# A change to a kernel

A Trainium2 kernel in raw Bass. Each change is traced through the code before it is run; then its result is given, and at the end why.

## The inputs

The reference program's inputs, by name, type and shape:

~~~text
L0_attn_x: float32 [8, 512, 256]
L0_attn_qw: float32 [256, 256]
L0_attn_qb: float32 [256]
L0_attn_kw: float32 [256, 256]
L0_attn_vw: float32 [256, 256]
L0_attn_vb: float32 [256]
L0_attn_ow: float32 [256, 256]
L0_attn_ob: float32 [256]
L0_attn_lna_w: float32 [256]
L0_attn_lnb_w: float32 [256]
L0_attn_lnc_w: float32 [16]
L0_attn_lnd_w: float32 [16]
L0_attn_lqw: float32 [16, 16]
L0_attn_lqb: float32 [16]
L0_attn_lkw: float32 [16, 16]
L0_attn_lkb: float32 [16]
L0_attn_lvw: float32 [16, 16]
L0_attn_lvb: float32 [16]
L0_ffn_router_weight: float32 [32, 256]
L0_ffn_router_bias: float32 [32]
L0_ffn_gate_w: float32 [32, 128, 256]
L0_ffn_up_w: float32 [32, 128, 256]
L0_ffn_down_w: float32 [32, 256, 128]
L0_ffn_shared_gate_w: float32 [256, 256]
L0_ffn_shared_up_w: float32 [256, 256]
L0_ffn_shared_down_w: float32 [256, 256]
~~~

## The kernel

This version passes the check below. Parts that the changes do not touch are left out, as marked.

~~~python
from contextlib import ExitStack
import numpy as np
import concourse.bass as bass
from concourse import mybir
F32 = mybir.dt.float32
BF16 = mybir.dt.bfloat16
I32 = mybir.dt.int32
U16 = mybir.dt.uint16
U32 = mybir.dt.uint32
ALU = mybir.AluOpType
ACT = mybir.ActivationFunctionType
AX = mybir.AxisListType
P = 128
BATCH, CTX, D = 8, 512, 256
HEADS, HD = 16, 16
ROWS = 16
TOKENS = BATCH * CTX
TT = TOKENS // P
REST = (CTX - ROWS) // ROWS
E, I, TOPK = 32, 128, 4
GROUPS, GSIZE, TOPG = 4, 8, 2
PAIRS = TOKENS * TOPK
KC = D // P
EPS = 1e-5
MASKED = -1e30
ITERATIONS = 3
DIFF_LIMIT, DIFF_FACTOR = 0.01, 0.1
ROUTE_SCALE = 2.5
SLOT_TILES = 160
assert (PAIRS + E * (P - 1)) // P <= SLOT_TILES
GROUPS_OF_TILES = [(1, 9), (9, 17), (17, 25), (25, 32)]
POOL_GROUPS = [2, 3]
OUT_GROUPS = [(0, 1), (1, 9), (9, 17), (17, 25), (25, 28), (28, 30), (30, 32)]
LOADS = 8
CODE = 0x800
HOTS = 8
HOTBUFS = 4
CODED = 5
N_MASKS = 20
N_CONSTS = 26
STEPS = 12
WEIGHT_PARTS = 2 * TOPK + 2
SHARED_AT = [10, 11]
EXPERTS_AT = [s for s in range(STEPS) if s not in SHARED_AT]
NEXP = len(EXPERTS_AT)
BODIES = SLOT_TILES // NEXP
FIXED = BODIES - 2
LATE = TT - FIXED
SUMS_FIRST = 8
LATE_NAMED = 5
RING = 5
LAG = 3
EIDS = 12
assert LATE % 2 == 0 and NEXP == 2 * RING
ATT_STEPS = 4 + 6 * ITERATIONS - 1 + 3
LOGIT_STEPS = [4 + 6 * it + 2 for it in range(ITERATIONS)]
TILES_AT = [0, 0, 8, 8, 8, 7] + [0] * (ATT_STEPS - 6)
ROUTED_AT = 5
assert sum(TILES_AT) == TT - 1 and TILES_AT[ROUTED_AT]
ROOTS = [1, 1, GROUPS_OF_TILES[0], GROUPS_OF_TILES[1], HEADS, GROUPS_OF_TILES[2], GROUPS_OF_TILES[3],
         *[HEADS] * ITERATIONS, 1]
ROW_PARTS = [("lna", D), ("lnb", D), ("ob", D), ("lqb", HD), ("lkb", HD), ("lvb", HD), ("lnc", HD),
             ("lnd", HD), ("bias", E)]
ROW_AT = {}
for _name, _n in ROW_PARTS:
    ROW_AT[_name] = (sum(n for _, n in ROW_PARTS[:len(ROW_AT)]), _n)
ROW_LEN = sum(n for _, n in ROW_PARTS)
def wait_count(eng, sem, body, per_body, offset, loop_from=1):
    if isinstance(body, int):
        count = body * per_body + offset
        if per_body == STEPS:
            count -= max(0, body - FIXED) * (STEPS - NEXP)
        if count > 0:
            eng.wait_ge(sem, count)
    else:
        assert loop_from * per_body + offset > 0
        eng.wait_ge(sem, body * per_body + offset)
def used_parts(eng, slots, part):
    for body in range(FIXED, BODIES):
        with eng.If(slots > body * NEXP * P):
            part(body)
def late_loop(eng, parts, first):
    def turn_of(turn):
        for i in range(2):
            for part, offset in parts:
                if not isinstance(turn, int) or 0 <= 2 * turn + i + offset < LATE:
                    part(turn, i + offset)
# ... lines 88 to 94 left out
def build_program(nc, x, qkvo, gate_up, down, sh_gate_up, sh_down, router, rows, cols, local, out,
                  tokens_dram, pairs_dram):
    ctx = ExitStack()
    with ctx:
        def sb(name, shape, dt=F32):
            return ctx.enter_context(nc.sbuf_tensor(name, shape, dt))
        def sem(name):
            return ctx.enter_context(nc.semaphore(name))
        two_banks = [ctx.enter_context(nc.psum_tensor(f"two_banks{i}", [P, 2, 512], F32)) for i in range(4)]
        bank = [two_banks[i // 2][:, i % 2, :] for i in range(8)]
# ... lines 105 to 113 left out
        ident = sb("ident", [P, P])
# ... lines 115 to 125 left out
        eids = sb("eids", [1, BODIES, EIDS], I32)
        def row(name):
            a, n = ROW_AT[name]
            return row_sb[:, a:a + n]
# ... lines 130 to 132 left out
        def piece(k, n=1):
            return scratch[:, k * TT * E:(k + n) * TT * E]
# ... lines 135 to 150 left out
        loopb = sb("loopb", [P, 22 * D])
        def lb(k, n=1):
            return loopb[:, k * D:(k + n) * D]
# ... lines 154 to 192 left out
        blockw = lb(0, 3).rearrange("p (m h d) -> p m h d", m=6, d=HD)[:, 0:3]
        at_a, at_b, at_c = lb(3), lb(4), lb(5)
        at_d = lb(6)
        inT = lb(7, 2).rearrange("p (m c t) -> p m c t", m=2, c=KC)
        q_cur = lb(9).rearrange("p (c t) -> p c t", c=KC)
        at_T = lb(10).rearrange("p (c t) -> p c t", c=KC)
        att_out = lb(11, 3).rearrange("p (i n) -> p i n", i=3)
        prob = lb(14, 2)
        probT = lb(16, 2).rearrange("p (j t) -> p j t", j=4)
        keys = att_mem[:, 8 * D:16 * D].rearrange("p (c h t) -> p c h t", c=KC, t=P)
        vals = lb(18, 4).rearrange("p (g n) -> p g n", g=4)
        hst = sb("hst", [P, 6, HEADS])
        dsum = sb("dsum", [P, 4])
        stop_i = sb("stop_i", [P, 1], I32)
        ones_f = lb(0, 3)[:, 4 * P:5 * P]
        att_x_in = sem("att_x_in")
        x_in = [sem(f"x_in{g}") for g in range(len(GROUPS_OF_TILES))]
# ... lines 210 to 213 left out
        bias_added = sem("bias_added")
        var_ready = sem("var_ready")
        rstd_ready = sem("rstd_ready")
        norm_ready = sem("norm_ready")
        xn_ready = sem("xn_ready")
        xn_turned = sem("xn_turned")
        xnT_ready = sem("xnT_ready")
        logits_done = sem("logits_done")
        tok_stored = [sem(f"tok_stored{s}") for s in range(4)]
        att_ready = sem("att_ready")
        att_pe = sem("att_pe")
        att_exp = sem("att_exp")
        dve_seq = sem("dve_seq")
        pool_seq = sem("pool_seq")
        scores_done = sem("scores_done")
        hot_ready = sem("hot_ready")
        counts_done = sem("counts_done")
        places_ready = sem("places_ready")
        places_hot = sem("places_hot")
        pairs_hot = sem("pairs_hot")
        pairs_used = sem("pairs_used")
        rows_hot = sem("rows_hot")
        pairs_coded = sem("pairs_coded")
        codes_kept = sem("codes_kept")
        ecol_ready = sem("ecol_ready")
# ... lines 239 to 263 left out
        late_hid = sem("late_hid")
        late_hturned = sem("late_hturned")
        late_hT = sem("late_hT")
        late_down = sem("late_down")
        late_y = sem("late_y")
        late_added = sem("late_added")
        pairs_in = [sem(f"pairs_in{s}") for s in range(LOADS)]
        added = sem("added")
        tile_summed = sem("tile_summed")
        stored = sem("stored")
        turn_ps = [bank[0][:, 0:D].rearrange("p (c t) -> p c t", c=KC),
                   bank[1][:, 0:D].rearrange("p (c t) -> p c t", c=KC)]
        logit_ps = [bank[2], bank[3]]
        att_ps = bank[4:8]
        x_rest = x[:, ROWS:CTX, :].rearrange("b (q j) d -> b q (j d)", j=REST)
        out_rest = out[:, ROWS:CTX, :].rearrange("b (q j) d -> b q (j d)", j=REST)
        tok_tiles = tokens_dram.rearrange("(p t) d -> p t d", t=TT)
        pair_tiles = pairs_dram.rearrange("(p t k) d -> p t (k d)", t=TT, k=TOPK)
        tile_order = list(range(1, TT)) + [0]
        block = ctx.enter_context(nc.Block())
        @block.sync
        def _(sp):
            sp.dma_start(x_sb[:, 0, :], x[:, 0:ROWS, :]).then_inc(att_x_in, 16)
            sp.dma_start(row_sb[:, :], rows.to_broadcast([P, ROW_LEN])).then_inc(small_in, 16)
            sp.dma_start(rt_w[:, :, :], router).then_inc(small_in, 16)
            for g, (a, b) in enumerate(GROUPS_OF_TILES):
# ... lines 290 to 318 left out
            def store(a, b):
                if b == 1:
                    sp.dma_start(out[:, 0:ROWS, :], x_sb[:, 0, :]).then_inc(stored, 16)
                else:
                    sp.dma_start(out_rest[:, :, (a - 1) * D:(b - 1) * D],
                                 x_sb[:, a:b, :].rearrange("p j d -> p (j d)")).then_inc(stored, 16)
# ... lines 325 to 340 left out
            def const(ins):
                made[0] += 1
                ins.then_inc(consts_made, 1)
                pool.wait_ge(consts_made, made[0])
# ... lines 345 to 349 left out
            def inverse_root(what):
                rstds[0] += 1
                pool.wait_ge(var_ready, rstds[0])
                if what == HEADS:
                    pool.tensor_tensor(hst[:, 3, :], hst[:, 2, :], half[:, 0:HEADS], ALU.pow).then_inc(rstd_ready, 1)
                else:
                    a, b = (0, 1) if what == 1 else what
                    pool.tensor_tensor(rstd[:, a:b], var_e[:, a:b], half[:, a:b], ALU.pow).then_inc(rstd_ready, 1)
# ... lines 358 to 405 left out
            def gather(k, index):
                pool.indirect_dma_start(out=xg[:, k, :], out_offset=None, in_=tokens_dram,
                                        in_offset=bass.IndirectOffsetOnAxis(ap=index, axis=0)
                                        ).then_inc(gathered[k], 16)
            for k in range(RING):
                gather(k, tok_at[:, k:k + 1])
            def wait_before_dma(sem_, body, per_body, offset):
                wait_count(pool, sem_, body, per_body, offset)
                if not isinstance(body, int):
                    pool.sem_inc(pool_seq, 1)
            def scatter_rows(u, index):
                pool.indirect_dma_start(out=pairs_dram, out_offset=bass.IndirectOffsetOnAxis(ap=index, axis=0),
                                        in_=yb[u], in_offset=None, bounds_check=PAIRS - 1,
                                        oob_is_err=False).then_inc(scattered[u], 16)
            def scatter(body, u):
                back, column = divmod(u, NEXP)
                if column % RING == 0:
                    wait_before_dma(pairs_staged, body, 2, 2 * back + column // RING + 1)
                wait_before_dma(y_ready, body, STEPS, back * STEPS + EXPERTS_AT[column] + 1)
                scatter_rows(column, stage_s[:, column:column + 1])
            def body_of(body, first, last):
                for u, step in enumerate(EXPERTS_AT):
                    k = u % RING
                    if k == 0:
                        wait_before_dma(tokens_staged, body, 2, 1 + u // RING)
                    if not (last and u >= NEXP - RING):
                        wait_before_dma(x_turned, body, STEPS, step + 1)
                        gather(k, stage_g[:, u:u + 1])
                    if not (first and u < LAG):
                        scatter(body, u - LAG)
# ... lines 436 to 458 left out
            def late_input(turn, i):
                if isinstance(turn, int) and 2 * turn + i < LATE_NAMED:
                    return
                wait_count(pool, late_turned, turn, 2, i - 1, 2)
                src = late_x[:, 2 * turn + i, :] if isinstance(turn, int) else (
                    late_x[:, bass.ds(turn * 2 + i, 1), :].rearrange("p a d -> p (a d)"))
                pool.tensor_copy(xs[:, i % 2, :], src).then_inc(late_ready, 1)
            def late_gating(turn, i):
                wait_count(pool, late_gated, turn, 2, i + 1, 2)
                wait_count(pool, late_hturned, turn, 2, i - 1, 2)
                pool.tensor_tensor(late_h[:, i % 2], late_silu[:, i % 2], late_up[:, i % 2], ALU.mult
                                   ).then_inc(late_hid, 1)
            def late_add(turn, i):
                wait_count(pool, late_y, turn, 2, i + 1, 2)
                if isinstance(turn, int):
                    xt = x_sb[:, TT - LATE + 2 * turn + i, :]
                else:
                    xt = x_sb[:, bass.ds(turn * 2 + (TT - LATE + i), 1), :].rearrange("p a d -> p (a d)")
                pool.tensor_tensor(xt, xt, late_out[i % 2], ALU.add).then_inc(late_added, 1)
# ... lines 478 to 481 left out
        def _(act):
# ... lines 483 to 485 left out
            def normalise(n, t):
                if n >= 4:
                    act.wait_ge(tok_stored[n % 4], 16 * (n // 4))
                    act.wait_ge(xn_turned, n - 3)
                act.activation(xn[:, n % 4, :], x_sb[:, t, :], ACT.Identity, bias=shift[:, t:t + 1],
                               scale=rstd[:, t:t + 1]).then_inc(xn_ready, 1)
            def keep_turned(n):
                act.wait_ge(xn_turned, n + 1)
                if n >= 2:
                    act.wait_ge(logits_done, n - 1)
                act.activation(xnT[:, n % 2], turn_ps[n % 2], ACT.Copy).then_inc(xnT_ready, 1)
            def scores(a, b):
                for h in range(2):
                    lo, hi = max(a, 16 * h), min(b, 16 * h + 16)
                    if lo < hi:
                        act.activation(sc3[:, lo:hi, :], logit_ps[h][:, (lo - 16 * h) * E:(hi - 16 * h) * E]
                                       .rearrange("p (t e) -> p t e", e=E), ACT.Sigmoid).then_inc(scores_done, 1)
            def load_table(function):
                act.activation(table_out[:, :], half[:, 0:1], function)
            act.wait_ge(consts_made, 1)
            n = exps = 0
            for step, tiles in enumerate(TILES_AT):
# ... lines 508 to 525 left out
                if step + 1 in LOGIT_STEPS:
                    act.wait_ge(att_pe, step + 1)
                    act.activation(at_T[:, :, :].rearrange("p c t -> p (c t)"), att_ps[1][:, 0:D], ACT.Copy
                                   ).then_inc(att_ready, 1)
                if step - 1 in LOGIT_STEPS:
                    act.wait_ge(att_pe, step + 1)
                    act.activation(probT[:, :, :].rearrange("p j t -> p (j t)"), att_ps[3][:, :], ACT.Copy
                                   ).then_inc(att_ready, 1)
# ... lines 534 to 542 left out
            def code_pairs(i):
                for b in range(HOTBUFS):
                    act.wait_ge(rows_hot, i * HOTBUFS + b + 1)
                    for h in range(CODED):
                        if isinstance(i, int):
                            scale = code_f[:, b * HOTS + h:b * HOTS + h + 1]
                        else:
                            scale = code_f[:, bass.ds(i * (HOTBUFS * HOTS) + (b * HOTS + h), 1)]
                        ins = act.activation(hotr[b][:, :, h], hotr[b][:, :, h], ACT.Copy, scale=scale)
                    ins.then_inc(pairs_coded, 1)
# ... lines 553 to 555 left out
            def keep_x(body, step):
                wait_count(act, x_turned, body, STEPS, step + 1)
                wait_count(act, gu_done, body, STEPS, step - 1)
                act.activation(xT[:, step % 2], turn_ps[step % 2], ACT.Copy).then_inc(xT_ready, 1)
            def gate(body, step):
                wait_count(act, gu_done, body, STEPS, step + 1)
                wait_count(act, hid_ready, body, STEPS, step - 1)
                act.activation(silu[:, step % 2], bank[2 + step % 2][:, 0:I], ACT.Silu).then_inc(silu_done, 1)
            def stage_tokens(body, h):
                for k in range(RING):
                    wait_count(act, gathered[k], body, 16 * 2, 16 * h if not isinstance(body, int) or body else 0)
                at, first = h * RING, body * NEXP + h * RING
                act.activation(stage_g[:, at:at + RING], tok_at[:, bass.ds(first + RING, RING)], ACT.Copy
                               ).then_inc(tokens_staged, 1)
            def stage_pairs(body, h):
                for k in range(RING):
                    wait_count(act, scattered[h * RING + k], body, 16, 0)
                at, first = h * RING, body * NEXP + h * RING
                act.activation(stage_s[:, at:at + RING], pair_at[:, bass.ds(first, RING)], ACT.Copy
                               ).then_inc(pairs_staged, 1)
            def part(body):
                keep_x(body, 0)
                keep_x(body, 1)
                for step in range(NEXP):
                    gate(body, step)
                    if step + 2 < NEXP:
                        keep_x(body, step + 2)
                through(body)
            def through(body):
                for written in (xT_ready, silu_done):
                    wait_count(act, written, body + 1, STEPS, 0)
            def body_of(body, last):
                for step in range(STEPS):
                    gate(body, step)
                    if not (last and step + 2 >= STEPS):
                        keep_x(body, step + 2)
                    if step in (0, RING):
                        stage_pairs(body, step // RING)
                    if step == RING - 3 and not (isinstance(body, int) and body == 0):
                        stage_tokens(body, 1)
                    if step == NEXP - 3 and not last:
                        stage_tokens(body + 1, 0)
# ... lines 598 to 610 left out
            def late_keep_x(turn, i):
                wait_count(act, late_turned, turn, 2, i + 1, 2)
                wait_count(act, late_gu, turn, 2, i - 1, 2)
                act.activation(xT[:, i % 2], turn_ps[i % 2], ACT.Copy).then_inc(late_xT, 1)
            def late_gate(turn, i):
                wait_count(act, late_gu, turn, 2, i + 1, 2)
                wait_count(act, late_hid, turn, 2, i - 1, 2)
                gu = bank[2 + i % 2][:, :].rearrange("p (m k i) -> p m k i", m=2, k=2)
                act.activation(late_silu[:, i % 2].rearrange("p (m i) -> p m i", m=2), gu[:, :, 0, :], ACT.Silu)
                act.activation(late_up[:, i % 2].rearrange("p (m i) -> p m i", m=2), gu[:, :, 1, :], ACT.Copy
                               ).then_inc(late_gated, 1)
            def late_keep_hid(turn, i):
                wait_count(act, late_hturned, turn, 2, i + 1, 2)
                wait_count(act, late_down, turn, 2, i - 1, 2)
                act.activation(late_hidT[:, i % 2].rearrange("p m t -> p (m t)"), bank[4 + i % 2][:, 0:2 * P], ACT.Copy
                               ).then_inc(late_hT, 1)
            def late_keep_y(turn, i):
                wait_count(act, late_down, turn, 2, i + 1, 2)
                wait_count(act, late_added, turn, 2, i - 1, 2)
                act.activation(late_out[i % 2], bank[6 + i % 2][:, 0:D], ACT.Copy).then_inc(late_y, 1)
            act.wait_ge(experts_done, 3)
            late_loop(act, [(late_gate, 0), (late_keep_x, 1), (late_keep_hid, -1), (late_keep_y, -2)],
                      first=lambda: late_keep_x(0, 0))
        @block.tensor
        def _(pe):
            pe.wait_ge(consts_made, 3)
            pe.wait_ge(small_in, 32)
            def turn(n):
                pe.wait_ge(xn_ready, n + 1)
                if n >= 2:
                    pe.wait_ge(xnT_ready, n - 1)
                for c in range(KC):
                    ins = pe.transpose(turn_ps[n % 2][:, c, :], xn[:, n % 4, c * P:(c + 1) * P], ident[:, :])
                ins.then_inc(xn_turned, 1)
            def logits(n, t):
                pe.wait_ge(xnT_ready, n + 1)
                o = logit_ps[t // 16][:, (t % 16) * E:(t % 16 + 1) * E]
                for c in range(KC):
                    ins = pe.matmul(o, xnT[:, n % 2, c, :], rt_w[:, c, :], start=(c == 0), stop=(c == KC - 1),
                                    skip_group_check=True)
                ins.then_inc(logits_done, 1)
            step, turned = [0], [0]
            def after_dve():
                for _ in range(TILES_AT[step[0]]):
                    n = turned[0]
                    turn(n)
                    if n:
                        logits(n - 1, tile_order[n - 1])
                    turned[0] += 1
                if step[0] == ROUTED_AT:
                    logits(TT - 2, tile_order[TT - 2])
                step[0] += 1
                pe.wait_ge(att_ready, step[0])
            after_dve()
            pe.wait_ge(attw_in, 48)
            for m, src in enumerate((at_a, at_b)):
                for c in range(KC):
                    ins = pe.transpose(att_ps[0][:, (m * KC + c) * P:(m * KC + c + 1) * P],
                                       src[:, c * P:(c + 1) * P], ident[:, :])
            ins.then_inc(att_pe, 1)
            after_dve()
            for m, src in ((0, 0), (1, 1), (2, 1)):
                for c in range(KC):
                    for k in range(KC):
                        ins = pe.matmul(att_ps[1 + m][:, c * P:(c + 1) * P], w4[:, m, k, c * P:(c + 1) * P],
                                        inT[:, src, k, :], start=(k == 0), stop=(k == KC - 1))
            ins.then_inc(att_pe, 1)
            after_dve()
            for m, src in ((0, at_T), (1, at_d.rearrange("p (c t) -> p c t", c=KC))):
                for c in range(KC):
                    ins = pe.matmul(att_ps[m][:, c * P:(c + 1) * P], src[:, c, :],
                                    blockw[:, 1 + m].rearrange("p h d -> p (h d)"), start=True, stop=True)
            ins.then_inc(att_pe, 1)
            after_dve()
            for c in range(KC):
                ins = pe.transpose(att_ps[2][:, c * P:(c + 1) * P], at_a[:, c * P:(c + 1) * P], ident[:, :])
            for g in range(4):
                ins = pe.matmul(att_ps[(0, 3)[g // 2]][:, (g % 2) * D:(g % 2 + 1) * D],
                                spread[:, g].rearrange("p a t -> p (a t)"), at_b, start=True, stop=True)
            ins.then_inc(att_pe, 1)
            for it in range(ITERATIONS):
                after_dve()
                for c in range(KC):
                    ins = pe.matmul(att_ps[0][:, c * P:(c + 1) * P], q_cur[:, c, :],
                                    blockw[:, 0].rearrange("p h d -> p (h d)"), start=True, stop=True)
                ins.then_inc(att_pe, 1)
                after_dve()
                for c in range(KC):
                    ins = pe.transpose(att_ps[1][:, c * P:(c + 1) * P], at_a[:, c * P:(c + 1) * P], ident[:, :])
                ins.then_inc(att_pe, 1)
                after_dve()
                for g in range(4):
                    for c in range(KC):
                        ins = pe.matmul(att_ps[2][32 * g:32 * g + 32, c * D:(c + 1) * D],
                                        at_T[:, c, 32 * g:32 * g + 32],
                                        keys[:, c, :, 32 * g:32 * g + 32], start=True, stop=True)
                ins.then_inc(att_pe, 1)
                after_dve()
                for j in range(4):
                    ins = pe.transpose(att_ps[3][:, j * P:(j + 1) * P], prob[:, j * P:(j + 1) * P], ident[:, :])
                ins.then_inc(att_pe, 1)
                after_dve()
                for g in range(4):
                    for j in range(4):
                        ins = pe.matmul(att_ps[0][32 * g:32 * g + 32, 64 * j:64 * j + 64],
                                        probT[:, j, 32 * g:32 * g + 32], vals[:, g, 64 * j:64 * j + 64],
                                        start=True, stop=True)
                ins.then_inc(att_pe, 1)
                if it < ITERATIONS - 1:
                    after_dve()
                    for c in range(KC):
                        ins = pe.transpose(att_ps[1][:, c * P:(c + 1) * P],
                                           att_out[:, it, c * P:(c + 1) * P], ident[:, :])
                    ins.then_inc(att_pe, 1)
            after_dve()
            pe.matmul(att_ps[2][:, 0:1], ones_f[:, :], dsum[:, 0:1], start=True, stop=True).then_inc(att_pe, 1)
            after_dve()
            for c in range(KC):
                ins = pe.transpose(att_ps[1][:, c * P:(c + 1) * P], at_a[:, c * P:(c + 1) * P], ident[:, :])
            ins.then_inc(att_pe, 1)
            after_dve()
            for k in range(KC):
                ins = pe.matmul(att_ps[0][:, 0:D], at_T[:, k, :], w4[:, 3, k, :], start=(k == 0), stop=(k == KC - 1))
            ins.then_inc(att_pe, 1)
            assert step[0] == ATT_STEPS
            def pairs_before(a, b):
                for k in range(TOPK):
                    ins = pe.matmul(bank[4 + a // 16][:, (a % 16) * E:((b - 1) % 16 + 1) * E], lower[:, :],
                                    hot_b[:, k, a:b, :].rearrange("p t e -> p (t e)"),
                                    start=(k == 0), stop=(k == TOPK - 1), skip_group_check=True)
                return ins
            def pairs_of(a, b):
                at = (a + 1) % TT
                for h in range(2):
                    o = bank[6 + h].rearrange("p (e t) -> p e t", t=TT)[:, :, at:at + b - a]
                    for k in range(TOPK):
                        ins = pe.matmul(o, ones_b[:, :], hot_b[:, k, a:b, 16 * h:16 * h + 16].rearrange("p t e -> p e t"),
                                        start=(k == 0), stop=(k == TOPK - 1), skip_group_check=True)
                return ins
            pe.wait_ge(hot_ready, 1)
# ... lines 751 to 760 left out
            def codes(i, first=False, last=False):
                for b in range(HOTBUFS):
                    pe.wait_ge(pairs_hot, i * HOTBUFS + b + 1)
                    pe.wait_ge(pairs_coded, i * HOTBUFS + b + 1)
                    for h in range(HOTS):
                        ins = pe.matmul(bank[0][:, 0:SLOT_TILES], hotr[b][:, :, h], hotj[b][:, :, h],
                                        start=(first and b == h == 0),
                                        stop=(last and b == HOTBUFS - 1 and h == HOTS - 1))
                    ins.then_inc(pairs_used, 1)
# ... lines 770 to 792 left out
            def gate_up_of(body, step, eid):
                wait_count(pe, xT_ready, body, STEPS, step + 1)
                wait_count(pe, hid_ready, body, STEPS, step - 1)
                for c in range(KC):
                    if eid is None:
                        w = sgu_w[:, SHARED_AT.index(step), c, :]
                    else:
                        w = gu_w[:, bass.ds(eid, 1), c, :].rearrange("p a i -> p (a i)")
                    ins = pe.matmul(bank[2 + step % 2][:, 0:2 * I], xT[:, step % 2, c, :], w, start=(c == 0),
                                    stop=(c == KC - 1))
                ins.then_inc(gu_done, 1)
            def turn_hid(body, step):
                wait_count(pe, hid_ready, body, STEPS, step + 1)
                wait_count(pe, hidT_ready, body, STEPS, step - 1)
                pe.transpose(bank[4 + step % 2][:, 0:P], hid[:, step % 2], ident[:, :]).then_inc(hid_turned, 1)
            def down_of(body, step, eid):
                wait_count(pe, hidT_ready, body, STEPS, step + 1)
                wait_count(pe, y_ready, body, STEPS, step - 1)
                if eid is None:
                    w = sdn_w[:, SHARED_AT.index(step % STEPS), :]
                else:
                    w = dn_w[:, bass.ds(eid, 1), :].rearrange("p a d -> p (a d)")
                pe.matmul(bank[6 + step % 2][:, 0:D], hidT[:, step % 2], w, start=True, stop=True).then_inc(y_done, 1)
            def body_of(body, first, last, steps=STEPS):
                src = (eids[0:1, body, 0:NEXP] if isinstance(body, int)
# ... lines 818 to 836 left out
            def part(body):
                turn_x(body, 0)
                turn_x(body, 1)
                body_of(body, True, True, NEXP)
# ... lines 841 to 849 left out
            def late_turn(turn, i):
                if isinstance(turn, int):
                    src = late_x[:, 2 * turn + i, :]
                else:
                    src = xs[:, i % 2, :]
                    wait_count(pe, late_ready, turn, 2, i + 1 - LATE_NAMED, 2)
                wait_count(pe, late_xT, turn, 2, i - 1, 2)
                for c in range(KC):
                    ins = pe.transpose(turn_ps[i % 2][:, c, :], src[:, c * P:(c + 1) * P], ident[:, :])
                ins.then_inc(late_turned, 1)
            def late_gate_up(turn, i):
                wait_count(pe, late_xT, turn, 2, i + 1, 2)
                wait_count(pe, late_gated, turn, 2, i - 1, 2)
                for m in range(2):
                    for c in range(KC):
                        ins = pe.matmul(bank[2 + i % 2][:, m * 2 * I:(m + 1) * 2 * I], xT[:, i % 2, c, :],
                                        sgu_w[:, m, c, :], start=(c == 0), stop=(c == KC - 1))
                ins.then_inc(late_gu, 1)
            def late_turn_hid(turn, i):
                wait_count(pe, late_hid, turn, 2, i + 1, 2)
                wait_count(pe, late_hT, turn, 2, i - 1, 2)
                for m in range(2):
                    ins = pe.transpose(bank[4 + i % 2][:, m * P:(m + 1) * P], late_h[:, i % 2, m * P:(m + 1) * P],
                                       ident[:, :])
                ins.then_inc(late_hturned, 1)
            def late_down_of(turn, i):
                wait_count(pe, late_hT, turn, 2, i + 1, 2)
                wait_count(pe, late_y, turn, 2, i - 1, 2)
                for m in range(2):
                    ins = pe.matmul(bank[6 + i % 2][:, 0:D], late_hidT[:, i % 2, m, :], sdn_w[:, m, :],
                                    start=(m == 0), stop=(m == 1))
                ins.then_inc(late_down, 1)
# ... lines 882 to 886 left out
        def _(dve):
            done = [0]
            def seq(ins):
                done[0] += 1
                ins.then_inc(dve_seq, 1)
                dve.wait_ge(dve_seq, done[0])
            roots = [0]
            def root():
                roots[0] += 1
                dve.wait_ge(rstd_ready, roots[0])
            def ask_root(a, b):
                dve.tensor_scalar(var_e[:, a:b], mv[:, a:b, 1:2].rearrange("p t a -> p (t a)"), EPS, None, ALU.add
                                  ).then_inc(var_ready, 1)
            def shifts(a, b):
                root()
                dve.scalar_tensor_tensor(shift[:, a:b], mv[:, a:b, 0:1].rearrange("p t a -> p (t a)"), -1.0,
                                         rstd[:, a:b], ALU.mult, ALU.mult).then_inc(norm_ready, 1)
            def statistics(g):
                a, b = GROUPS_OF_TILES[g]
# ... lines 906 to 918 left out
            def route(a, b):
                n = b - a
                TG = n * GROUPS
                dve.wait_ge(scores_done, 3 if a == 0 else 2)
                dve.wait_ge(consts_made, N_CONSTS)
                sel_ab = sel[:, a * E:b * E]
# ... lines 925 to 931 left out
                seq(dve.tensor_tensor(lo, s8[:, :, 0:4], s8[:, :, 4:8], ALU.min))
                yield
                for level, width in enumerate((2, 1)):
                    h_new, h_min, l_max, l_new = [work[:, 1 + level, k * TG:(k + width) * TG].rearrange(
# ... lines 936 to 941 left out
                    hi, lo = h_new, l_new
                    yield
                def groups(k):
                    return small[:, k, 0:TG].rearrange("p (t g) -> p t g", g=GROUPS)
                gs, beats = groups(0), groups(1)
                seq(dve.tensor_tensor(small[:, 0, 0:TG], hi.rearrange("p n a -> p (n a)"),
                                      lo.rearrange("p n a -> p (n a)"), ALU.add))
                dve.tensor_copy(beats, iota_g[:, :].unsqueeze(1).to_broadcast([P, n, GROUPS]))
                wins = []
                for d in range(1, GROUPS):
                    c = groups(1 + d)[:, :, 0:GROUPS - d]
                    ins = dve.tensor_tensor(c, gs[:, :, 0:GROUPS - d], gs[:, :, d:GROUPS], ALU.is_ge)
                    wins.append(c)
                seq(ins)
                yield
                for d, c in enumerate(wins, 1):
                    seq(dve.tensor_tensor(beats[:, :, 0:GROUPS - d], beats[:, :, 0:GROUPS - d], c, ALU.add))
                    seq(dve.tensor_tensor(beats[:, :, d:GROUPS], beats[:, :, d:GROUPS], c, ALU.subtract))
                yield
                seq(dve.tensor_scalar(small[:, 5, 0:TG], small[:, 1, 0:TG], float(GROUPS - TOPG), None, ALU.is_ge))
                seq(dve.tensor_tensor(s8, s8, small[:, 5, 0:TG].unsqueeze(2).to_broadcast([P, TG, GSIZE]), ALU.mult))
                yield
                for t in range(a, b):
                    ins = dve.max(top8[:, t, :], sel3[:, t - a, :])
                    if t % 8 == 7:
                        yield
                seq(ins)
                for t in range(a, b):
                    ins = dve.max_index(idx8[:, t, :], top8[:, t, :], sel3[:, t - a, :])
                    if t % 8 == 7:
                        yield
                seq(ins)
                seq(dve.tensor_copy(idxf[:, a:b, :], idx8[:, a:b, 0:TOPK]))
                for k in range(TOPK):
                    ins = dve.tensor_tensor(hot_b[:, k, a:b], iota_e[:, :].unsqueeze(1).to_broadcast([P, n, E]),
                                            idxf[:, a:b, k:k + 1].to_broadcast([P, n, E]), ALU.is_equal)
                    if k == TOPK - 1:
                        ins.then_inc(hot_ready, 1)
                    yield
            others = route(1, TT)
            def fill(parts):
                for _ in range(parts):
                    next(others, None)
            pes, exps = [0], [0]
            def to_pe(ins):
                ins.then_inc(att_ready, 1)
            def from_pe():
                pes[0] += 1
                dve.wait_ge(att_pe, pes[0])
            def by_scalar():
                pes[0] += 1
            dve.wait_ge(att_x_in, 16)
            x0 = x_sb[:, 0, :]
            def centred(dst, src):
                seq(dve.bn_stats(stats[:, 0, :], src))
                seq(dve.bn_aggr(mv[:, 0, :], stats[:, 0, :]))
                ask_root(0, 1)
                root()
                seq(dve.tensor_scalar(dst, src, mv[:, 0, 0:1], rstd[:, 0:1], ALU.subtract, ALU.mult))
            centred(at_c, x0)
            centred(at_d, at_c)
            dve.wait_ge(small_in, 32)
# ... lines 1004 to 1033 left out
            def heads(ap):
                return ap.rearrange("p (h d) -> p h d", d=HD)
            def per_head(ap):
                return ap.unsqueeze(2).to_broadcast([P, HEADS, HD])
            def per_dim(ap):
                return ap.unsqueeze(1).to_broadcast([P, HEADS, HD])
            def head_norm(dst, ps, bias, weight, fill_wait):
                seq(dve.tensor_tensor(heads(at_c), heads(ps), per_dim(row(bias)), ALU.add))
                seq(dve.tensor_tensor(at_d, at_c, at_c, ALU.mult))
                seq(dve.tensor_reduce(hst[:, 0, :], heads(at_d), AX.X, ALU.add))
                dve.tensor_scalar(hst[:, 2, :], hst[:, 0, :], 1.0 / HD, EPS, ALU.mult, ALU.add).then_inc(var_ready, 1)
                fill_wait()
                root()
                seq(dve.tensor_tensor(heads(at_c), heads(at_c), per_head(hst[:, 3, :]), ALU.mult))
                return dve.tensor_tensor(heads(dst), heads(at_c), per_dim(row(weight)), ALU.mult)
            seq(dve.tensor_tensor(heads(at_b), heads(att_ps[1][:, 0:D]), per_dim(row("lvb")), ALU.add))
            to_pe(head_norm(at_a, att_ps[0][:, 0:D], "lkb", "lnd", lambda: statistics(2)))
            shifts(*GROUPS_OF_TILES[2])
            statistics(3)
            shifts(*GROUPS_OF_TILES[3])
            from_pe()
            for c in range(KC):
                dve.tensor_tensor(keys[:, c], att_ps[2][:, c * P:(c + 1) * P].unsqueeze(1).to_broadcast([P, HEADS // 2, P]),
                                  head_mask[:, :].unsqueeze(2).to_broadcast([P, HEADS // 2, P]), ALU.mult)
            for g in range(4):
                ps = att_ps[(0, 3)[g // 2]][:, (g % 2) * D:(g % 2 + 1) * D]
                ins = dve.tensor_tensor(vals[:, g].rearrange("p (j q d) -> p j q d", j=4, q=4),
                                        ps.rearrange("p (j q d) -> p j q d", j=4, q=4),
                                        quad_mask[:, :].unsqueeze(1).unsqueeze(3).to_broadcast([P, 4, 4, HD]), ALU.mult)
            to_pe(ins)
            prob3 = prob.rearrange("p (h k) -> p h k", k=32)
            def per_row(ap):
                return ap.unsqueeze(2).to_broadcast([P, HEADS, 32])
            for it in range(ITERATIONS):
                from_pe()
                to_pe(head_norm(at_a, att_ps[0][:, 0:D], "lqb", "lnc", lambda: fill(2 if it else 0)))
                by_scalar()
                fill(2)
                from_pe()
                seq(dve.tensor_tensor(prob3, att_ps[2][:, :].rearrange("p (h k) -> p h k", k=32),
                                      batch_mask[:, :, :].rearrange("p a k -> p (a k)").unsqueeze(1).to_broadcast([P, HEADS, 32]),
                                      ALU.add))
                seq(dve.tensor_reduce(hst[:, 0, :], prob3, AX.X, ALU.max))
                exps[0] += 2
                dve.tensor_tensor(prob3, prob3, per_row(hst[:, 0, :]), ALU.subtract).then_inc(att_exp, 1)
                dve.wait_ge(att_exp, exps[0])
                to_pe(dve.tensor_reduce(hst[:, 1, :], prob3, AX.X, ALU.add))
                by_scalar()
                fill(2)
                from_pe()
                seq(dve.reciprocal(hst[:, 4, :], hst[:, 1, :]))
                o = att_out[:, it, :]
                ins = dve.tensor_tensor(heads(o), heads(att_ps[0][:, 0:D]), per_head(hst[:, 4, :]), ALU.mult)
                if it < ITERATIONS - 1:
                    to_pe(ins)
                    fill(1)
                    from_pe()
                    to_pe(dve.tensor_tensor(q_cur[:, :, :].rearrange("p c t -> p (c t)"),
                                            q_cur[:, :, :].rearrange("p c t -> p (c t)"), att_ps[1][:, 0:D], ALU.add))
                    fill(1)
                else:
                    seq(ins)
            for _ in others:
                pass
            seq(dve.tensor_tensor(at_b, att_out[:, 1, :], att_out[:, 0, :], ALU.subtract))
            to_pe(dve.tensor_reduce(dsum[:, 0:1], at_b, AX.X, ALU.add, apply_absolute_value=True))
            from_pe()
            seq(dve.tensor_scalar(dsum[:, 1:2], att_ps[2][:, 0:1], 1.0 / (TOKENS * D), None, ALU.mult))
            seq(dve.tensor_scalar(dsum[:, 2:3], dsum[:, 1:2], DIFF_FACTOR, DIFF_LIMIT, ALU.mult, ALU.add))
            seq(dve.tensor_tensor(dsum[:, 3:4], dsum[:, 1:2], dsum[:, 2:3], ALU.is_lt))
            seq(dve.tensor_copy(stop_i[:, :], dsum[:, 3:4]))
            seq(dve.tensor_copy(at_a, att_out[:, 2, :]))
            to_pe(dve.copy_predicated(at_a, stop_i[:, 0:1].to_broadcast([P, D]), att_out[:, 1, :]))
            from_pe()
            to_pe(dve.tensor_copy(at_T[:, :, :].rearrange("p c t -> p (c t)"), att_ps[1][:, 0:D]))
            from_pe()
            seq(dve.tensor_tensor(at_a, x0, row("ob"), ALU.add))
            seq(dve.tensor_tensor(x0, att_ps[0][:, 0:D], at_a, ALU.add))
            seq(dve.bn_stats(stats[:, 0, :], x0))
            seq(dve.bn_aggr(mv[:, 0, :], stats[:, 0, :]))
            ask_root(0, 1)
            shifts(0, 1)
            rest, number, tiles, ends = (e_row[:, k, :] for k in range(4))
            counts = two_banks[3][:, :, :].rearrange("p h (e t) -> p (h e) t", t=TT)
            dve.memset(e_row[:, :, :], 0.0)
            resets_et = resets.rearrange("p (e t) -> p e t", t=TT)
            seq(dve.memset(resets, 1.0))
            dve.memset(resets_et[:, :, 0:1], 0.0)
            dve.wait_ge(counts_done, 1)
            seq(dve.tensor_reduce(rest, counts[:, :, 2:TT], AX.X, ALU.add))
            seq(dve.tensor_tensor(rest, rest, counts[:, :, 0:1].rearrange("p e a -> p (e a)"), ALU.add))
            for _ in route(0, 1):
# ... lines 1126 to 1131 left out
            seq(dve.scalar_tensor_tensor(number, counts[:, :, 1:2].rearrange("p e a -> p (e a)"), float(P - 1), rest,
                                         ALU.add, ALU.add))
            seq(dve.tensor_scalar(number, number, 2 * PAIRS - P, None, ALU.bitwise_and))
            seq(dve.tensor_copy(tiles, number))
            seq(dve.tensor_tensor_scan(ends, e_row[:, 6, :], tiles, 0.0, ALU.add, ALU.add))
            seq(dve.tensor_tensor(counts[:, :, 0:1].rearrange("p e a -> p (e a)"), ends, tiles, ALU.subtract))
            seq(dve.tensor_tensor_scan(before, resets, two_banks[3][:, :, :].rearrange("p h n -> p (h n)"), 0.0,
                                       ALU.mult, ALU.add))
            pos3 = pos.rearrange("p (t e) -> p t e", e=E)
            dve.wait_ge(counts_done, 3)
# ... lines 1142 to 1157 left out
            def hot_pairs(i, first=False):
                for b in range(HOTBUFS):
                    if not first:
                        dve.wait_ge(pairs_used, i * HOTBUFS + b - (HOTBUFS - 1))
                    def by(columns, h, n):
                        at = b * HOTS + h
                        columns = (columns[:, at:(b + 1) * HOTS] if first
                                   else columns[:, bass.ds(i * (HOTBUFS * HOTS) + at, HOTS - h)])
                        return columns.unsqueeze(1).to_broadcast([P, n, HOTS - h])
# ... lines 1167 to 1170 left out
                    dve.tensor_tensor(hotr[b][:, :, CODED:HOTS], hotr[b][:, :, CODED:HOTS], by(codes_b, CODED, P),
                                      ALU.mult).then_inc(pairs_hot, 1)
            hot_pairs(0, first=True)
            with dve.Fori(1, TT * TOPK // (HOTBUFS * HOTS)) as i:
# ... lines 1175 to 1190 left out
            dve.tensor_copy(eids[0:1, :, 0:NEXP], bank[1][0:1, 0:SLOT_TILES].rearrange("p (b n) -> p b n", n=NEXP)
                            ).then_inc(tables_ready, 1)
            dve.tensor_scalar(tok_at[:, :], pair_0, 2, None, ALU.arith_shift_right).then_inc(tables_ready, 1)
            sum4 = small[:, 6, 0:TT]
            hot_score = cnt.rearrange("p (t e) -> p t e", e=E)
# ... lines 1196 to 1210 left out
            def hidden(body, step):
                wait_count(dve, silu_done, body, STEPS, step + 1)
                wait_count(dve, hid_turned, body, STEPS, step - 1)
                dve.tensor_tensor(hid[:, step % 2], silu[:, step % 2], bank[2 + step % 2][:, I:2 * I], ALU.mult
                                  ).then_inc(hid_ready, 1)
            def keep_hid(body, step):
                wait_count(dve, hid_turned, body, STEPS, step + 1)
                wait_count(dve, y_done, body, STEPS, step - 1)
                dve.tensor_copy(hidT[:, step % 2], bank[4 + step % 2][:, 0:P]).then_inc(hidT_ready, 1)
            def keep_y(body, step):
                s = step % STEPS
# ... lines 1222 to 1235 left out
            def drain(body, steps):
                keep_hid(body, steps - 1)
                keep_y(body, steps - 2)
                keep_y(body, steps - 1)
                for written in (hid_ready, hidT_ready, y_ready):
                    wait_count(dve, written, body + 1, STEPS, 0)
            def part(body):
                for step in range(NEXP):
                    hidden(body, step)
                    if step >= 1:
                        keep_hid(body, step - 1)
                    if step >= 2:
                        keep_y(body, step - 2)
                drain(body, NEXP)
            def body_of(body, first):
                for step in range(STEPS):
                    hidden(body, step)
                    if not (first and step < 1):
                        keep_hid(body, step - 1)
                    if not (first and step < 2):
                        keep_y(body, step - 2)
                    if first and 1 <= step <= WEIGHT_PARTS:
                        weights(step - 1)
# ... lines 1259 to 1266 left out
            for t in range(0, TT - SUMS_FIRST, 2):
                for k in range(TOPK):
                    for tile in (t, t + 1):
# ... lines 1270 to 1275 left out
                        ins = dve.scalar_tensor_tensor(x_sb[:, tile, :], load4[:, tile % LOADS, k, :],
                                                       wts[:, tile, k:k + 1], x_sb[:, tile, :], ALU.mult, ALU.add)
                        ins.then_inc(added if k < TOPK - 1 else tile_summed, 1)
            sums = (TT - SUMS_FIRST) * (TOPK - 1)
            def add_sums(t):
                for tile in (t, t + 1):
                    dve.wait_ge(added, sums_at[tile])
                    dve.wait_ge(late_added, tile - (TT - LATE) + 1)
                    dve.tensor_tensor(x_sb[:, tile, :], x_sb[:, tile, :], load4[:, tile % LOADS, 0, :], ALU.add
                                      ).then_inc(tile_summed, 1)
# ... lines 1286 to 1303 left out
def kernel(**inputs):
# ... lines 1305 to 1307 left out
    def chunked(w):
        w = w.reshape(*w.shape[:-2], -1, P, w.shape[-1])
        return np.ascontiguousarray(np.moveaxis(w, -2, 0))
# ... lines 1311 to 1314 left out
    arrays = {
# ... lines 1316 to 1324 left out
        "in_local": np.ascontiguousarray(
            np.stack([np.tile(a[n].T, (P // HD, 1)) for n in ("lqw", "lkw", "lvw")], axis=1)),
    }
    nc = bacc.Bacc("TRN2", target_bir_lowering=False, num_devices=1)
    args = [nc.dram_tensor(n, v.shape, mybir.dt.from_np(v.dtype), kind="ExternalInput").ap()
            for n, v in arrays.items()]
    out = nc.dram_tensor("out", (BATCH, CTX, D), F32, kind="ExternalOutput").ap()
    tokens_dram = nc.dram_tensor("tokens_dram", (TOKENS, D), F32).ap()
    pairs_dram = nc.dram_tensor("pairs_dram", (PAIRS, D), F32).ap()
# ... lines 1334 to 1337 left out
~~~

## The check

Each version is built for the chip and then run in the instruction-level simulator with its race detector on. The run must end, and the outputs must be finite and agree with the reference within bounds. A version can fail by a data race, a semaphore race, a deadlock, NaN or inf, wrong values, a read of memory that it has not written, or a refusal by the build. The simulator fills memory that was never written with NaN and refuses most reads of bytes that still belong to an earlier tile.

## Change 1, to the kernel above

~~~diff
--- before.py
+++ after.py
@@ -52,7 +52,7 @@
 LAG = 3
 EIDS = 12
 assert LATE % 2 == 0 and NEXP == 2 * RING
-ATT_STEPS = 4 + 6 * ITERATIONS - 1 + 3
+ATT_STEPS = 4 + 6 * ITERATIONS - 1 + 2
 LOGIT_STEPS = [4 + 6 * it + 2 for it in range(ITERATIONS)]
 TILES_AT = [0, 0, 8, 8, 8, 7] + [0] * (ATT_STEPS - 6)
 ROUTED_AT = 5
@@ -223,6 +223,8 @@
         att_ready = sem("att_ready")
         att_pe = sem("att_pe")
         att_exp = sem("att_exp")
+        diff_ready = sem("diff_ready")
+        diff_summed = sem("diff_summed")
         dve_seq = sem("dve_seq")
         pool_seq = sem("pool_seq")
         scores_done = sem("scores_done")
@@ -273,6 +275,7 @@
         stored = sem("stored")
         turn_ps = [bank[0][:, 0:D].rearrange("p (c t) -> p c t", c=KC),
                    bank[1][:, 0:D].rearrange("p (c t) -> p c t", c=KC)]
+        diff_ps = bank[1][:, D:D + 1]
         logit_ps = [bank[2], bank[3]]
         att_ps = bank[4:8]
         x_rest = x[:, ROWS:CTX, :].rearrange("b (q j) d -> b q (j d)", j=REST)
@@ -694,6 +697,9 @@
                     ins = pe.matmul(att_ps[0][:, c * P:(c + 1) * P], q_cur[:, c, :],
                                     blockw[:, 0].rearrange("p h d -> p (h d)"), start=True, stop=True)
                 ins.then_inc(att_pe, 1)
+                if it == ITERATIONS - 1:
+                    pe.wait_ge(diff_ready, 1)
+                    pe.matmul(diff_ps, ones_f[:, :], dsum[:, 0:1], start=True, stop=True).then_inc(diff_summed, 1)
                 after_dve()
                 for c in range(KC):
                     ins = pe.transpose(att_ps[1][:, c * P:(c + 1) * P], at_a[:, c * P:(c + 1) * P], ident[:, :])
@@ -723,10 +729,9 @@
                                            att_out[:, it, c * P:(c + 1) * P], ident[:, :])
                     ins.then_inc(att_pe, 1)
             after_dve()
-            pe.matmul(att_ps[2][:, 0:1], ones_f[:, :], dsum[:, 0:1], start=True, stop=True).then_inc(att_pe, 1)
-            after_dve()
             for c in range(KC):
-                ins = pe.transpose(att_ps[1][:, c * P:(c + 1) * P], at_a[:, c * P:(c + 1) * P], ident[:, :])
+                ins = pe.transpose(att_ps[1][:, c * P:(c + 1) * P], att_out[:, ITERATIONS - 1, c * P:(c + 1) * P],
+                                   ident[:, :])
             ins.then_inc(att_pe, 1)
             after_dve()
             for k in range(KC):
@@ -1064,9 +1069,24 @@
             prob3 = prob.rearrange("p (h k) -> p h k", k=32)
             def per_row(ap):
                 return ap.unsqueeze(2).to_broadcast([P, HEADS, 32])
+            def difference():
+                seq(dve.tensor_tensor(at_b, att_out[:, 1, :], att_out[:, 0, :], ALU.subtract))
+                dve.tensor_reduce(dsum[:, 0:1], at_b, AX.X, ALU.add, apply_absolute_value=True
+                                  ).then_inc(diff_ready, 1)
+            def decide():
+                dve.wait_ge(diff_summed, 1)
+                seq(dve.tensor_scalar(dsum[:, 1:2], diff_ps, 1.0 / (TOKENS * D), None, ALU.mult))
+                seq(dve.tensor_scalar(dsum[:, 2:3], dsum[:, 1:2], DIFF_FACTOR, DIFF_LIMIT, ALU.mult, ALU.add))
+                seq(dve.tensor_tensor(dsum[:, 3:4], dsum[:, 1:2], dsum[:, 2:3], ALU.is_lt))
+                seq(dve.tensor_copy(stop_i[:, :], dsum[:, 3:4]))
+            def while_root(it):
+                if it == ITERATIONS - 1:
+                    decide()
+                elif it:
+                    fill(2)
             for it in range(ITERATIONS):
                 from_pe()
-                to_pe(head_norm(at_a, att_ps[0][:, 0:D], "lqb", "lnc", lambda: fill(2 if it else 0)))
+                to_pe(head_norm(at_a, att_ps[0][:, 0:D], "lqb", "lnc", lambda: while_root(it)))
                 by_scalar()
                 fill(2)
                 from_pe()
@@ -1090,24 +1110,19 @@
                     from_pe()
                     to_pe(dve.tensor_tensor(q_cur[:, :, :].rearrange("p c t -> p (c t)"),
                                             q_cur[:, :, :].rearrange("p c t -> p (c t)"), att_ps[1][:, 0:D], ALU.add))
-                    fill(1)
+                    if it == 1:
+                        difference()
+                    else:
+                        fill(1)
                 else:
                     seq(ins)
+            to_pe(dve.copy_predicated(att_out[:, 2, :], stop_i[:, 0:1].to_broadcast([P, D]), att_out[:, 1, :]))
             for _ in others:
                 pass
-            seq(dve.tensor_tensor(at_b, att_out[:, 1, :], att_out[:, 0, :], ALU.subtract))
-            to_pe(dve.tensor_reduce(dsum[:, 0:1], at_b, AX.X, ALU.add, apply_absolute_value=True))
-            from_pe()
-            seq(dve.tensor_scalar(dsum[:, 1:2], att_ps[2][:, 0:1], 1.0 / (TOKENS * D), None, ALU.mult))
-            seq(dve.tensor_scalar(dsum[:, 2:3], dsum[:, 1:2], DIFF_FACTOR, DIFF_LIMIT, ALU.mult, ALU.add))
-            seq(dve.tensor_tensor(dsum[:, 3:4], dsum[:, 1:2], dsum[:, 2:3], ALU.is_lt))
-            seq(dve.tensor_copy(stop_i[:, :], dsum[:, 3:4]))
-            seq(dve.tensor_copy(at_a, att_out[:, 2, :]))
-            to_pe(dve.copy_predicated(at_a, stop_i[:, 0:1].to_broadcast([P, D]), att_out[:, 1, :]))
             from_pe()
             to_pe(dve.tensor_copy(at_T[:, :, :].rearrange("p c t -> p (c t)"), att_ps[1][:, 0:D]))
+            seq(dve.tensor_tensor(at_a, x0, row("ob"), ALU.add))
             from_pe()
-            seq(dve.tensor_tensor(at_a, x0, row("ob"), ALU.add))
             seq(dve.tensor_tensor(x0, att_ps[0][:, 0:D], at_a, ALU.add))
             seq(dve.bn_stats(stats[:, 0, :], x0))
             seq(dve.bn_aggr(mv[:, 0, :], stats[:, 0, :]))
~~~

### Trace

1. The diff in order.
- `ATT_STEPS` goes from 24 to 23, which changes the length of `TILES_AT`.
- Two semaphores are added: `diff_ready` and `diff_summed`.
- `diff_ps = bank[1][:, D:D+1]` is a new view of column 256 of bank 1.
- PE, last iteration: a wait on `diff_ready` and a matmul of `ones_f` and `dsum[:, 0:1]` into `diff_ps`.
- PE tail: the ones matmul and one `after_dve()` go; the transposes read `att_out[:, 2]` in place of `at_a`.
- DVE: `difference`, `decide` and `while_root` are added, and the root filler changes.
- DVE, end of iteration 1: `difference()` in place of `fill(1)`.
- DVE tail: `copy_predicated` in place on `att_out[:, 2]` before `others` is drained; the old difference block goes; the `at_a` sum moves before the last `from_pe()`.

2. Step count on PE. There are four `after_dve()` calls before the loop, 5+1, 5+1 and 5 in the iterations, then two: 4+17+2 = 23. `ATT_STEPS` = 4+18-1+2 = 23, so `assert step[0] == ATT_STEPS` holds. `TILES_AT` has 6+17 entries and its sum stays 31. `LOGIT_STEPS` stays 6, 12, 18. The highest step at which ACT acts in the printed lines is 19, below 23.

3. Values of `att_ready`. Call 5 is met by the `vals` product. In iteration 0, call 6 is `head_norm`, 7 is ACT's `at_T`, 8 the sum reduce, 9 ACT's `probT`, 10 `att_out`, 11 `q_cur`. Iteration 1 gives 12 to 17. Iteration 2 gives 18 to 21. Call 22 is the new `to_pe(dve.copy_predicated(...))`, and 23 the `at_T` copy. Each has exactly one producer. DVE reaches increment 22 only after `from_pe()` at 21, and PE gave that after its own wait for 21, so no other increment can stand in.

4. Values of `att_pe`. In iteration 2 DVE waits for 17, skips 18, waits for 19, skips 20, waits for 21. The tail then waits for 22 (transposes) and 23 (output projection). PE increments `att_pe` once after each of its 23 calls; the diff matmul increments only `diff_summed`. The counts agree.

5. Can the new waits cycle? At the end of iteration 1, DVE sends `q_cur` (17), then runs `difference()` with no wait on PE, and raises `diff_ready`. PE passes 17, issues the `q_cur` matmuls, increments `att_pe`, passes `diff_ready` and runs the ones matmul. DVE in iteration 2 passes 17, does the first four operations of `head_norm`, raises `var_ready`, and waits in `decide()` for `diff_summed`. Nothing PE needs for that matmul comes after `decide()`. Pool answers `var_ready` independently, and `root()` follows. The number of roots is unchanged. No cycle.

6. Who writes the matmul's operands? `dsum[:, 0:1]` comes from the reduce carrying `diff_ready`. Its input `at_b` comes from a `seq` subtraction. `att_out[:, 0]` and `att_out[:, 1]` carry `to_pe`, and each is followed by a `from_pe()` on an `att_pe` that PE gives only after that `att_ready`; so both have completed. This matters because the Trainium skill's Vector page says a same-engine read after write is not safe by program order.

7. Does `at_b` (lb(4)) still have a reader? PE's `vals` matmuls read it before `att_pe` 4, and DVE has passed that. The later printed code of the loop uses `at_a`, `at_c`, `at_d`. Overwriting is ordered.

8. `ones_f` is read earlier than before. Is it ready? It is columns 512:640 of lb(0,3); `blockw` takes columns 0:384 there, so they do not overlap. Its writer is in left-out lines. If it is one of the constants, DVE passes `dve.wait_ge(consts_made, N_CONSTS)` in `route` at the first `fill(2)` of iteration 0, and `diff_ready` comes later on that queue, so PE inherits the order. The printed lines show nothing against this.

9. Bank 1: does ACT still read `turn_ps[1]` when PE writes column 256? The bank collision rule covers disjoint columns too, and the start flag clears the bank's bits. All 31 turns fall in steps 2 to 5, and at `ROUTED_AT` PE runs `logits(30, ...)`, which waits `xnT_ready` for 31. Every ACT copy from banks 0 and 1 has finished long before iteration 2. No sum is open in bank 1.

10. Bank 1 afterwards: `decide()` reads `diff_ps` in a `seq` operation after `diff_summed`. PE's next instructions are behind `after_dve()` for 18, raised after `decide()`, and write bank 5. Tile 0's transpose into bank 1 needs `xn_ready` from tile 0's normalisation, which needs the x0 statistics computed much later. The [P,1] fp32 read by VectorE and the N=1 output fit in one bank.

11. `decide()` inside `head_norm`: it writes `dsum[:, 1:4]` and `stop_i`, never `at_c` or `hst`, so Pool's power on `hst[:, 2]` into `hst[:, 3]` is undisturbed. Its own chain is `seq` throughout. PE's only read of `dsum` is column 0. The filler lambda runs within its own trip, so `it` is right: 0 nothing, 1 `fill(2)`, 2 `decide()`.

12. In-place select: `att_out[:, 2]` was finished by `seq(ins)`; `att_out[:, 1]` and `stop_i` are complete. If stop is set, row 1 replaces row 2, otherwise row 2 stays. That equals the old result in `at_a`. PE transposes after 22, so it sees the selected data.

13. Draining `others` while PE transposes: could `route` overwrite `att_out`? `att_out` is lb(11, 3) in `loopb`, and nothing that `route` writes (`sel`, `work`, `small`, `top8`, `idx8`, `idxf`, `hot_b`) lies there. The printed part of `route` touches no bank 5. Fewer fills only move work to the drain, and PE waits on `hot_ready` after its attention work.

14. The moved `at_a = x0 + row("ob")`: PE's last read of `at_a` is the iteration 2 transpose (`att_pe` 18), and DVE is past 22. The tail no longer transposes `at_a`, so it cannot be clobbered under PE. `x0` is not written until the next line, after `from_pe()` for 23 and the `seq` of `at_a`. `at_T` was last read by PE before 19, so its rewrite at 22 is ordered.

15. Reuse of loopb afterwards: DVE passes 22 and 23 before producing x0, so both new PE readers, of `att_out` and of `ones_f`, are finished before the later phases that depend on x0. Part of that reuse is in left-out lines. Two extra semaphores are a small growth.

16. Weighing: counts on both handshakes agree, and values are algebraically unchanged. The riskiest new access is the write to bank 1 column 256 beside the turn area; the `xnT_ready` wait in `logits(TT - 2, ...)` closes its start, and the `att_ready` chain its end. The residue is the unseen writer of `ones_f`. The forecast is that the version should pass.

Verdict before the run: it passes the check (chance of passing: 91 in 100).

### Result

The version failed with a data race.

~~~text
RaceCondition: Single-core race (core 0)
READ(loopb) without proper synchronization with prior op WRITE(loopb) which is DVE instruction #240, but this READ is only synchronized with DVE instructions through #239.
Prior Instruction I-4875 : DVE TensorTensor wait:S[att_pe]>=19 out=[dt.float32@loopb_set+3584:[[5632, 128], [1, 512]]] in=[dt.float32@two_banks3_set:[[1024, 128], [1, 512]], dt.float32@batch_mask_set:[[32, 128], [0, 16], [1, 32]]] op=AluOpType.add  update:S[dve_seq]++1
Current Instruction I-4877 : DVE TensorReduce wait:S[dve_seq]>=68 out=[dt.float32@hst_set:[[96, 128], [1, 16]]] in=[dt.float32@loopb_set+3584:[[5632, 128], [32, 16], [1, 32]]] op=AluOpType.max axis=AxisListType.X  update:S[dve_seq]++1
~~~

## Trying a fix

The reduce I-4877 waits for `dve_seq` >= 68. The `prob3` sum I-4875, DVE instruction #240, should supply increment 68, yet the wait covers only #239, so one increment is early. In `route`, the `max` and `max_index` loops yield at `t` = 31 and call `seq(ins)` only after resuming. `then_inc` then marks an instruction already issued, while `done[0]` did not count it in between. The old `fill` pairs likely resumed with no `seq` between. The change replaces `fill(1)` by `difference()` and drops the last root `fill(2)`. With one left-out yield, likely, the `fill(2)` before `att_pe` 19 now stops at part 15, the last `max_index`. The repair must increment and count before the yield, in both loops, independently of where fills fall.

~~~diff
--- before.py
+++ after.py
@@ -969,12 +969,14 @@
                 for t in range(a, b):
                     ins = dve.max(top8[:, t, :], sel3[:, t - a, :])
+                    if t == b - 1:
+                        seq(ins)
                     if t % 8 == 7:
                         yield
-                seq(ins)
                 for t in range(a, b):
                     ins = dve.max_index(idx8[:, t, :], top8[:, t, :], sel3[:, t - a, :])
+                    if t == b - 1:
+                        seq(ins)
                     if t % 8 == 7:
                         yield
-                seq(ins)
                 seq(dve.tensor_copy(idxf[:, a:b, :], idx8[:, a:b, 0:TOPK]))
                 for k in range(TOPK):
~~~

Each last search instruction now gets its increment, count and wait together before the generator can stop, so no later `seq` is satisfied one early. The number of `seq` calls and yields is unchanged, and `route(0, 1)` still calls `seq` at its only tile. No new wait crosses engines. What remains is a similar slip in left-out lines, or a fault in the reordered attention tail that this race hid; the traced handshakes make that unlikely. Chance of passing: 90 in 100.

The patched version passed the check.

The run confirms that the early increment was the fault and that nothing hidden behind it fails the check; the patched version was not run on a chip. It is a cure: each last search is counted before the pause. It gives up only letting the caller's work start before that wait. The cause's "one left-out yield, likely" is a guess, since five would fit too. Only one loop can have stopped badly at part 15, so the other hunk is not proven alone.

## Why change 1 failed

The rule is in `seq` itself: it attaches the increment and counts at the call, so it is right only if no other counted instruction was issued after `ins`. Before the change, `fill` stopped at totals 2, 4, 5, 6, 8, 10, 12, 13, 14, 16, 18 and 20, which missed 15. A chip is exposed too: the Trainium skill's Vector page reports stale same-engine reads after writes without a semaphore.

The trace in hindsight. Step 13 went wrong. It held that "Fewer fills only move work to the drain", and treated each `yield` as a harmless pause. It never asked what `route` leaves pending at each pause.

Adding up the `fill` arguments gives stops at 2, 4, 5, 6, 8, 10, 12, 13, 15 and 17 after the change, so the first stop that moves goes from 14 to 15. Left-out yields hide the exact offset, but the late `seq(ins)` is printed. In the version before the change only where the stops fell protected it. Step 16 fell with step 13: it named the unseen writer of `ones_f` as the residue, while the open risk was the moved stops.

Steps 6, 11 and 12 rest on `seq` making each result complete, which holds only while no late `seq(ins)` is outstanding. Step 11 checked which buffers `decide()` touches and not this. The handshake counts in steps 2 to 4 recount correctly, and the patched version passes with them unchanged.

To carry over. When a change alters how far an interleaved generator is advanced, check at every yield whether an issued instruction still awaits its `then_inc`, since a shared counter with waits between will then be met one increment early.
